# A change to a kernel

A Trainium2 kernel in Tile for eight cores. Each change is traced through the code before it is run; then its result is given, and at the end why.

## The inputs

From the reference program:

~~~python
kernel_name = 'mk_conv_preact_d2_conv_nhwc256_f69d02'
~~~

The reference program's inputs, by name, type and shape, before any split over the cores:

~~~text
x: bfloat16 [8, 64, 64, 256]
L0_conv_dw_w: bfloat16 [3, 3, 1, 256]
L0_conv_dw_b: bfloat16 [256]
L0_conv_om_w: bfloat16 [256, 864]
L0_conv_om_b: bfloat16 [864]
L0_conv_vp_w: bfloat16 [256, 256]
L0_conv_vp_b: bfloat16 [256]
L0_conv_op_w: bfloat16 [256, 256]
L1_conv_kernel: bfloat16 [3, 3, 256, 256]
L1_conv_bias: bfloat16 [256]
~~~

## The kernel

This version passes the check below. Parts that the changes do not touch are left out, as marked.

~~~python
from contextlib import ExitStack
import numpy as np
import concourse.bass as bass
import concourse.tile as tile
from concourse import mybir
from concourse.replica_groups import get_cc_xor_peer_info
BF = mybir.dt.bfloat16
F32 = mybir.dt.float32
U16 = mybir.dt.uint16
I32 = mybir.dt.int32
ALU = mybir.AluOpType
AF = mybir.ActivationFunctionType
AX = mybir.AxisListType
PSUM = bass.MemoryType.PSUM
def input_shard_spec():
    return {"x": (("core_a", "core_b", "hbm"), None, None, None)}
def _consts():
    ident = np.eye(128, dtype=np.float32)
    sh = np.zeros((128, 5, 64), np.float32)
    for i in range(2):
        for a in range(5):
            for p in range(64):
                q = p + a - 2
                if 0 <= q < 64:
                    sh[64 * i + p, a, q] = 1.0
    g8 = np.kron(np.eye(16, dtype=np.float32), np.ones((8, 8), np.float32))
    X = sum(np.eye(64, k=k, dtype=np.float32) for k in (-1, 0, 1))
    m0 = np.block([[X, X], [X, X]])
    z = np.zeros((64, 64), np.float32)
    mm = np.block([[z, z], [X, z]])
    mp = np.block([[z, X], [z, z]])
    e0 = np.zeros((128, 128), np.float32)
    e0[0, :] = 1.0
    e0[64, :] = 1.0
    cb = np.concatenate([ident, sh.reshape(128, 320), -sh.reshape(128, 320), e0], axis=1)
    cf = np.concatenate([g8, m0, mm, mp], axis=1)
    return cb.astype(np.float32), cf.astype(np.float32)
def _win(ap, dims, part=None):
    return bass.AP(tensor=ap.tensor, offset=ap.offset, ap=[part or list(ap.ap[0])] + [list(d) for d in dims])
def kernel(tc, ins, outs):
    nc = tc.nc
    out = outs[0]
    x = ins["x"][:, :, :, :].rearrange("n h w c -> (n h w) c").rearrange("(t p) c -> p t c", p=128)
    of = out[:, :, :, :].rearrange("n h w c -> n (h w) c")
    cb_np, cf_np = _consts()
    cb_d = nc.inline_tensor(cb_np, name="cb_tab")
    cf_d = nc.inline_tensor(cf_np, name="cf_tab")
    PE, ACT, DVE, POOL, SP = (
        mybir.EngineType.PE, mybir.EngineType.Activation, mybir.EngineType.DVE, mybir.EngineType.Pool, mybir.EngineType.SP,
    )
    with ExitStack() as top:
        P = lambda name, bufs=1, **kw: top.enter_context(tc.tile_pool(name=name, bufs=bufs, **kw))
        cpool = P("const")
        late = P("late")
        big = late.tile([128, 8, 2048], BF, name="big")
        xT = big[:].bitcast(F32).rearrange("p g (k n) -> p g k n", k=2)
        sums = late.tile([128, 2, 2, 8], F32, name="sums")
        viol = late.tile([128, 8, 3], F32, name="viol")
        neg1 = late.tile([128, 1], F32, name="neg1")
        nc.vector.memset(neg1[:], -1.0)
        warm = late.tile([128, 1], F32, name="warm")
        nc.scalar.activation(out=warm[:], in_=neg1[:], func=AF.Sqrt, scale=-1.0)
        cb = cpool.tile([128, 896], BF, name="cb")
        cf = cpool.tile([128, 512], F32, name="cf")
        ident = cb[:, 0:128]
        sh = cb[:, 128:448].rearrange("p (a q) -> p a q", a=5)
        shn = cb[:, 448:768].rearrange("p (a q) -> p a q", a=5)
        e0 = cb[:, 768:896]
        g8 = cf[:, 0:128]
        bm = [cf[:, 128:256], cf[:, 256:384], cf[:, 384:512]]
        ones = cpool.tile([128, 128], BF, name="ones")
        opw = cpool.tile([128, 2, 256], BF, name="opw")
        kb = cpool.tile([128, 9, 2, 256], BF, name="kb")
        alphab = cpool.tile([128, 256], F32, name="alphab")
        biasc = cpool.tile([128, 2], F32, name="biasc")
        with ExitStack() as l0:
            LP = lambda name, bufs=1, **kw: l0.enter_context(tc.tile_pool(name=name, bufs=bufs, **kw))
            per = LP("per")
            V = per.tile([128, 36, 256], BF, name="V")
            omw = per.tile([128, 4, 2, 27, 16], BF, name="omw")
            ombr = per.tile([128, 2, 27, 16], BF, name="ombr")
            xnp = per.tile([128, 2, 66, 66], BF, name="xnp")
            vpw = per.tile([128, 2, 8, 32], BF, name="vpw")
            vpbb = per.tile([128, 8, 32], BF, name="vpbb")
            diag = per.tile([128, 2, 9, 64], BF, name="diag")
            dwb = per.tile([128, 4], F32, name="dwb")
            with ExitStack() as pro:
                PP = lambda name, bufs=1, **kw: pro.enter_context(tc.tile_pool(name=name, bufs=bufs, **kw))
                pre = PP("pre")
                xR = pre.tile([128, 32, 256], BF, name="xR")
                omraw = pre.tile([128, 4, 864], BF, name="omraw")
                omb = pre.tile([128, 864], BF, name="omb")
                vpraw = pre.tile([128, 2, 256], BF, name="vpraw")
                rows = pre.tile([128, 256], BF, name="rows")
                vpb = pre.tile([128, 256], BF, name="vpb")
                dwc = pre.tile([128, 2, 11], F32, name="dwc")
                nc.gpsimd.dma_start(out=cb[:], in_=cb_d[:, :])
                nc.vector.memset(rows[:], 0.0)
                nc.sync.dma_start(out=rows[0:9, :], in_=ins["L0_conv_dw_w"][:, :, :, :].rearrange("a b o c -> (a b o) c"))
                nc.sync.dma_start(out=rows[9:10, :], in_=ins["L0_conv_dw_b"][:].rearrange("(o c) -> o c", o=1))
                nc.sync.dma_start(out=rows[10:11, :], in_=ins["L1_conv_bias"][:].rearrange("(o c) -> o c", o=1))
                for q in range(8):
                    nc.sync.dma_start(out=xR[:, 4 * q : 4 * q + 4, :], in_=x[:, 4 * q : 4 * q + 4, :])
                nc.vector.memset(omb[:], 0.0)
                nc.vector.memset(ones[:], 1.0)
# ... lines 106 to 126 left out
                with tc.tile_pool(name="ps0", bufs=1, space=PSUM) as ps0:
                    pR = ps0.tile([128, 2, 16], F32, name="pR")
                    for k in range(2):
                        nc.tensor.matmul(out=pR[:, k, 0:11], lhsT=rows[:, 128 * k : 128 * k + 128], rhs=ident[:, 0:11], start=True, stop=True)
                    pR2 = ps0.tile([128, 4], F32, name="pR2")
# ... lines 132 to 144 left out
                    bst = pre.tile([128, 2, 8, 6], F32, name="bst")
                    for q in range(8):
                        for k in range(2):
                            pt = ps0.tile([128, 512], BF, name="pt", bufs=4)
# ... lines 149 to 159 left out
                    mv1 = pre.tile([128, 2, 2], F32, name="mv1")
                    for k in range(2):
                        nc.vector.bn_aggr(out=mv1[:, k, :], in_=bst[:, k, :, :])
                    m21 = pre.tile([128, 2], F32, name="m21")
                    nc.vector.tensor_tensor(out=m21[:], in0=mv1[:, :, 0], in1=mv1[:, :, 0], op=ALU.mult)
                    nc.vector.tensor_tensor(out=mv1[:, :, 1], in0=mv1[:, :, 1], in1=m21[:], op=ALU.add)
                    rstd1 = pre.tile([128, 2], F32, name="rstd1")
                    nb1 = pre.tile([128, 2], F32, name="nb1")
                    pw = ps0.tile([128, 512], F32, name="pw")
                    for t in range(3):
                        nc.tensor.matmul(out=pw[:], lhsT=ident, rhs=big[:, 6:8, 768:1024], start=True, stop=True)
                    pg = ps0.tile([128, 4], F32, name="pg")
# ... lines 172 to 174 left out
                    mg = pre.tile([128, 2, 2], F32, name="mg")
# ... lines 176 to 199 left out
            def dw(r, k, pool, dst, off):
                pd = pool.tile([128, 2, 512], F32, name="po")
# ... lines 202 to 211 left out
                for i in range(2):
                    q = 2 * k + i
                    nc.scalar.activation(
                        out=dst[:, 2 * r : 2 * r + 2, off + 256 * q : off + 256 * q + 256], in_=pd[:, i, :].rearrange("p (g n) -> p g n", g=2),
                        func=AF.Identity, bias=dwb[:, q : q + 1], scale=1.0,
                    )
            with ExitStack() as mn:
                MP = lambda name, bufs=1, **kw: mn.enter_context(tc.tile_pool(name=name, bufs=bufs, reuse_waits="tile", **kw))
                w1 = MP("w1")
                w2 = MP("w2", 2)
                apool = MP("apool", 10)
                pso = MP("pso", 2, space=PSUM)
                psf = MP("psf", 1, space=PSUM)
                psm = MP("psm", 2, space=PSUM)
                mn.enter_context(tc.manual_schedule())
                st = [dict() for _ in range(9)]
                NP = lambda g, ax: (2, 2, 2, 1, 1)[ax] if g < 7 else 1
                def binarize():
                    pal = psm.tile([128, 256], F32, name="pm")
                    kf = kb[:].rearrange("p a b n -> p (a b) n")
                    for h in range(2):
                        T = w2.tile([128, 4, 4, 256], BF, name="Pt")
                        ka = _win(T[:, 0:1], [[256, 9], [1, 256]])
                        nc.vector.tensor_scalar(
                            out=ka.bitcast(U16), in0=kf[:, 9 * h : 9 * h + 9, :].bitcast(U16), scalar1=0x7FFF, scalar2=None, op0=ALU.bitwise_and
                        )
                        for t in range(9):
                            nc.tensor.matmul(
                                out=pal[:], lhsT=ones[:], rhs=_win(T[:, t // 4 : t // 4 + 1, t % 4, :], [[1, 256]]), start=(h + t == 0), stop=(h * 8 + t == 16)
                            )
                    nc.scalar.activation(out=alphab[:], in_=pal[:], func=AF.Copy, scale=4.0 / (2304.0 * 2304.0))
                def vrow(r):
                    pv = psm.tile([128, 2, 256], F32, name="pm")
                    hs, ps = ((1,), slice(64, 128)) if r < 0 else ((0,), slice(0, 64)) if r >= 32 else ((0, 1), slice(0, 128))
                    for d in range(2):
                        for k in range(2):
                            for h in hs:
                                nc.tensor.matmul(
                                    out=pv[64 * h : 64 * h + 64, d, :], lhsT=xnp[:, k, r + d + 1 + 32 * h, 1:65], rhs=vpw[:, k, :, :],
                                    start=(k == 0), stop=(k == 1), skip_group_check=True,
                                )
                    nc.vector.tensor_tensor(
                        out=V[ps, r + 2 : r + 4, :], in0=pv[ps, :, :],
                        in1=vpbb[ps].rearrange("p (o c) g -> p o (c g)", o=1).to_broadcast([ps.stop - ps.start, 2, 256]), op=ALU.add,
                    )
                def om(g, part):
                    D = st[g]
                    if part == 0:
                        D["M"] = w2.tile([128, 9, 4, 32], BF, name="Mm")
                        D["P"] = w2.tile([128, 18, 4, 32], BF, name="Pp")
                        D["N"] = w2.tile([128, 18, 4, 32], BF, name="Nn")
                        D["C"] = w2.tile([128, 9, 4, 32], BF, name="Cc")
                    u, gh = divmod(part, 2)
                    po = pso.tile([128, 2, 512], F32, name="po")
                    for q in range(5):
                        for j in range(2):
                            s = slice(64 * j, 64 * j + 64)
                            nc.tensor.matmul(
                                out=po[:, j, 0:432],
                                lhsT=big[s, g, 1024 + 256 * q + 128 * u : 1152 + 256 * q + 128 * u] if q < 4 else e0[s, :],
                                rhs=omw[s, q, gh, :, :] if q < 4 else ombr[s, gh, :, :], start=(q == 0), stop=(q == 4),
                            )
                    dst = lambda T: T[:].rearrange("p c (h u) g -> p h u c g", u=2)[:, :, u, :, 16 * gh : 16 * gh + 16]
                    src = lambda lo, hi: po[:, :, lo:hi].rearrange("p h (c g) -> p h c g", g=16)
                    nc.scalar.activation(out=dst(D["C"]), in_=src(0, 144), func=AF.Abs)
                    nc.scalar.activation(out=dst(D["N"]), in_=src(0, 288), func=AF.Relu, scale=-1.0)
                    if g == 0:
                        nc.vector.tensor_copy(out=dst(D["M"]), in_=src(288, 432))
                        nc.vector.tensor_scalar(out=dst(D["P"]), in0=src(0, 288), scalar1=0.0, scalar2=None, op0=ALU.max)
                    else:
                        nc.scalar.copy(out=dst(D["M"]), in_=src(288, 432))
                        nc.scalar.activation(out=dst(D["P"]), in_=src(0, 288), func=AF.Relu)
                fl = lambda T: T[:].rearrange("p c u g -> p (c u g)")
                def wp(g):
                    D = st[g]
                    Cy = fl(D["C"])
                    nc.vector.tensor_scalar(out=Cy, in0=Cy, scalar1=-1.0, scalar2=1.0, op0=ALU.mult, op1=ALU.add)
                    MY = w1.tile([128, 3, 9, 128], BF, name="MY")
                    for a, T in enumerate((fl(D["N"])[:, 0:1152], Cy, fl(D["P"])[:, 0:1152])):
                        nc.vector.tensor_tensor(out=MY[:, a, :, :].rearrange("p k n -> p (k n)"), in0=fl(D["M"]), in1=T, op=ALU.mult)
                    D["W"] = [MY]
                    for b, T in enumerate((D["N"], D["P"])):
                        W = w1.tile([128, 3, 9, 128], BF, name=f"W{b}")
                        nc.vector.tensor_tensor(
                            out=W[:].rearrange("p a k n -> p a (k n)"), in0=MY[:].rearrange("p a k n -> p a (k n)"),
                            in1=fl(T)[:, 1152:2304].rearrange("p (o n) -> p o n", o=1).to_broadcast([128, 3, 1152]), op=ALU.mult,
                        )
                        D["W"].append(W)
                def check(g, n):
                    D = st[g]
                    junk = w1.tile([128, 1152], BF, name="junk")
                    T = (fl(D["C"]), fl(D["N"])[:, 1152:2304], fl(D["P"])[:, 1152:2304])[n]
                    nc.scalar.activation(
                        out=junk[:], in_=T, func=AF.Relu, scale=1.0 if n else -1.0, bias=neg1[:, 0:1] if n else 0.0, accum_out=viol[:, g, n : n + 1]
                    )
                def ax_(g, ax):
                    D = st[g]
                    M1, Wn, Wp = D["W"]
                    pa = pso.tile([128, 2, 512], F32, name="po")
# ... lines 311 to 321 left out
                    A = apool.tile([128, 5, 2, 2, 32], BF, name="A")
# ... lines 323 to 327 left out
                def prod(g, ax, pool):
                    D = st[g]
# ... lines 330 to 334 left out
                    T = w2.tile([128, 2, 4, 256], BF, name="Pq") if pool else w2.tile([128, 4, 4, 256], BF, name="Pt")
# ... lines 336 to 342 left out
                def fin(g, ax, pool):
                    D = st[g]
                    if "pf" not in D:
                        D["pf"], D["n"] = psf.tile([128, 2, 512], F32, name="pf"), 0
# ... lines 347 to 356 left out
                def out0(g):
                    D = st[g]
                    D["oG"] = w1.tile([128, 4, 256], BF, name="oG")
                    nc.scalar.copy(out=D["oG"][:].rearrange("p u c -> p (u c)"), in_=D["pf"][:].rearrange("p h n -> p (h n)"))
                def out1(g):
                    D = st[g]
                    oG = D["oG"]
                    pt = psm.tile([128, 2, 4, 128], BF, name="pm")
                    for k in range(2):
                        for hu in range(4):
                            nc.tensor.transpose(out=pt[:, k, hu, :], in_=oG[:, hu, 128 * k : 128 * k + 128], identity=ident)
                    D["oT"] = w1.tile([128, 2, 512], BF, name="oT")
                    nc.scalar.copy(out=D["oT"][:].rearrange("p k n -> p (k n)"), in_=pt[:].rearrange("p k u n -> p (k u n)"))
                def out2(g):
                    D = st[g]
                    pxs = []
                    for co in range(2):
                        px = psm.tile([128, 512], F32, name="pm")
                        nc.tensor.matmul(out=px[:], lhsT=ident, rhs=big[:, g, 512 * co : 512 * co + 512], start=True, stop=False)
                        for k in range(2):
                            nc.tensor.matmul(out=px[:], lhsT=opw[:, k, 128 * co : 128 * co + 128], rhs=D["oT"][:, k, :], start=False, stop=(k == 1))
                        pxs.append(px)
                    for co in range(2):
                        nc.scalar.activation(out=xT[:, g, co, :], in_=pxs[co][:], func=AF.Copy, accum_out=sums[:, 0, co, g : g + 1])
                def sq(g):
                    for co in range(2):
                        junk = w1.tile([128, 1152], BF, name="junk")
                        nc.scalar.activation(out=junk[:, 0:512], in_=xT[:, g, co, :], func=AF.Square, accum_out=sums[:, 1, co, g : g + 1])
# ... lines 385 to 401 left out
                for g in range(8):
                    n1, n2 = g + 1 < 8, g + 2 < 8
                    for ax in range(5):
                        prod(g, ax, True)
                    if g == 0:
                        for ax in range(3):
                            prod(g, ax, False)
                    elif n1:
                        wp(g + 1)
                    seq = "o0 t d o1 o2 x p0 a0 f0 v0 o3 f1 a1 q c0 v1 p1 f2 a2 c1 p2 a3 c2 f3 p3 a4 p4 f4"
                    if g == 0:
                        seq = "m0 f0 m1 f1 p0 m2 f2 m3 p1 b w s d o0 p2 o1 a0 v0 o2 a1 c0 v1 a2 c1 o3 a3 c2 f3 p3 a4 p4 f4"
                    elif g == 7:
                        seq = "t f0 f1 p0 x q v0 f2 v1 p1 p2 f3 p3 p4 f4"
                    if g > 0:
                        out0(g - 1)
                        for ax in range(2):
                            prod(g, ax, False)
                    for it in seq.split():
                        n = int(it[1]) if len(it) > 1 else 0
                        if it[0] == "o" and n2:
                            om(g + 2, n)
                        elif it[0] == "m":
                            om(g + 1, n)
                        elif it[0] == "s":
                            nc.vector.tensor_scalar(out=kb[:], in0=kb[:], scalar1=0.0, scalar2=0.5, op0=ALU.is_gt, op1=ALU.subtract)
                        elif it[0] == "w":
                            wp(g + 1)
                        elif it[0] == "b":
                            binarize()
                        elif it[0] == "t" and g > 0:
                            out1(g - 1)
                        elif it[0] == "x" and g > 0:
                            out2(g - 1)
                        elif it[0] == "q" and g > 0:
                            sq(g - 1)
                        elif it[0] == "d" and g < 4:
                            dw(2 + g // 2, g % 2, pso, big, 1024)
                        elif it[0] == "p":
                            fin(g, n, True)
                        elif it[0] == "f":
                            fin(g, n, False)
                        elif it[0] == "a" and n1:
                            ax_(g + 1, n)
                        elif it[0] == "c" and n1:
                            check(g + 1, n)
                        elif it[0] == "v":
                            if n1:
                                vrow(4 * g + 6 + 2 * n)
                            for ax in ((2,), (3, 4))[n] if g else ((3,), (4,))[n]:
                                prod(g, ax, False)
                out0(7)
# ... lines 454 to 456 left out
            with ExitStack() as sl:
                SP_ = lambda name, bufs=1, **kw: sl.enter_context(tc.tile_pool(name=name, bufs=bufs, **kw))
                vt = SP_("vt")
                vp = SP_("vp", space=PSUM)
                vs = vt.tile([128, 1], F32, name="vs")
                vi = vt.tile([1, 1], I32, name="vi")
                nc.vector.tensor_reduce(out=vs[:], in_=viol[:].rearrange("p a b -> p (a b)"), axis=AX.X, op=ALU.add)
                pv_ = vp.tile([1, 1], F32, name="pv_")
                nc.tensor.matmul(out=pv_[:], lhsT=vs[:], rhs=neg1[:], start=True, stop=True)
                nc.vector.tensor_scalar(out=vi[:], in0=pv_[:], scalar1=0.0, scalar2=None, op0=ALU.is_lt)
                flag = nc.values_load(vi[0:1, 0:1], min_val=0, max_val=1)
                with tc.If(flag > 0, preferred_fallthrough_block=False):
                    _general(nc, tc, ins, x, dw, xnp, V, omw, ombr, e0, opw, ident, xT, sums)
        with ExitStack() as l1:
            LP = lambda name, bufs=1, **kw: l1.enter_context(tc.tile_pool(name=name, bufs=bufs, reuse_waits="tile", **kw))
            q1 = LP("q1")
            hp = q1.tile([128, 3, 2, 66, 64], BF, name="hp")
            ab = q1.tile([128, 2, 4096], BF, name="ab")
            xb = q1.tile([128, 2, 4096], BF, name="xb")
            Kc = q1.tile([128, 32], F32, name="Kc")
            recv = [q1.tile([128, 7, 4, 256], BF, name=f"recv{i}") for i in range(4)]
            nc.vector.memset(hp[:, :, :, 0:66:65, :], -0.5)
            nc.vector.memset(hp[:, 0, :, 1:65, 0:1], -0.5)
            nc.vector.memset(hp[:, 2, :, 1:65, 63:64], -0.5)
            st2 = q1.tile([128, 4], F32, name="st2")
            mean2 = q1.tile([128, 2], F32, name="mean2")
            nmean2 = q1.tile([128, 2], F32, name="nmean2")
            rstd2 = q1.tile([128, 2], F32, name="rstd2")
            ms2 = q1.tile([128, 2], F32, name="ms2")
            rs2 = q1.tile([128, 2, 2], BF, name="rs2")
            beta = q1.tile([128, 34], F32, name="beta")
            nc.vector.memset(beta[:], 0.0)
            ps2 = LP("ps2", 1, space=PSUM)
            q2 = LP("q2", 3)
            psc = LP("psc", 5, space=PSUM)
            psr = LP("psr", 2, space=PSUM)
            nc.vector.tensor_reduce(out=st2[:].rearrange("p (a b) -> p a b", a=2), in_=sums[:], axis=AX.X, op=ALU.add)
            psm2 = ps2.tile([128, 128], F32, name="psm2")
            pg2, pb, pk = psm2[:, 0:4], psm2[:, 32:96].rearrange("p (t n) -> p t n", n=2), psm2[:, 96:128]
            nc.tensor.matmul(out=pg2, lhsT=g8, rhs=st2[:], start=True, stop=True)
            nc.vector.tensor_scalar(out=mean2[:], in0=pg2[:, 0:2], scalar1=1.0 / 32768.0, scalar2=None, op0=ALU.mult)
            nc.vector.tensor_scalar(out=nmean2[:], in0=pg2[:, 0:2], scalar1=-1.0 / 32768.0, scalar2=None, op0=ALU.mult)
            nc.vector.tensor_scalar(out=ms2[:], in0=pg2[:, 2:4], scalar1=1.0 / 32768.0, scalar2=None, op0=ALU.mult)
            xv = lambda k, rc: xT[:, 4 * (rc % 2) : 4 * (rc % 2) + 4, k, 256 * (rc // 2) : 256 * (rc // 2) + 256]
            for rc in range(4):
                rr = slice(1 + 16 * rc, 17 + 16 * rc)
                for k in range(2):
                    nc.vector.tensor_scalar(
                        out=hp[:, 1, k, rr, :].rearrange("p (g y) x -> p g (y x)", y=4), in0=xv(k, rc),
                        scalar1=mean2[:, k : k + 1], scalar2=0.5, op0=ALU.is_gt, op1=ALU.subtract,
                    )
                nc.vector.tensor_copy(out=hp[:, 0, :, rr, 1:64], in_=hp[:, 1, :, rr, 0:63])
                nc.gpsimd.tensor_copy(out=hp[:, 2, :, rr, 0:63], in_=hp[:, 1, :, rr, 1:64])
                for k in range(2):
                    nc.scalar.activation(
                        out=ab[:, k, 1024 * rc : 1024 * rc + 1024].rearrange("p (g n) -> p g n", g=4), in_=xv(k, rc),
                        func=AF.Abs, bias=nmean2[:, k : k + 1],
                    )
            _rstd(nc, q1, mean2[:], ms2[:], rstd2, 1e-5, "b")
            nc.vector.tensor_copy(out=rs2[:, :, 0], in_=rstd2[:])
            nc.vector.tensor_tensor(out=rs2[:, :, 1], in0=rstd2[:], in1=rs2[:, :, 0], op=ALU.subtract)
            for t in range(32):
                for k in range(2):
                    nc.tensor.matmul(
                        out=pb[:, t, :], lhsT=ab[:, k, 128 * t : 128 * t + 128], rhs=rs2[:, k, :], start=(k == 0), stop=(k == 1), skip_group_check=True
                    )
            nc.vector.tensor_reduce(out=beta[:, 1:33], in_=pb, axis=AX.X, op=ALU.add)
            for n, o in ((0, 1), (1, 0), (2, 2)):
                nc.tensor.matmul(out=pk, lhsT=bm[n], rhs=beta[:, o : o + 32], start=(n == 0), stop=(n == 2))
            nc.vector.tensor_copy(out=Kc[:], in_=pk)
            groups = [list(range(8))]
            cc = None
            for pc_i in range(8):
                Y = q2.tile([128, 4, 256], BF, name="Y")
                for k in range(2):
                    o, h = 2 * (pc_i % 4), 256 * (pc_i // 4)
                    nc.vector.tensor_scalar(
                        out=xb[:, k, 512 * pc_i : 512 * pc_i + 512].rearrange("p (g n) -> p g n", g=2), in0=xT[:, o : o + 2, k, h : h + 256],
                        scalar1=biasc[:, k : k + 1], scalar2=None, op0=ALU.add,
                    )
                for tt in range(0, 4, 2):
                    t0 = 4 * pc_i + tt
                    pc = psc.tile([128, 2, 256], F32, name="pc")
                    for d in range(2):
                        n = 0
                        for ky in range(3):
                            for kx in range(3):
                                for k in range(2):
                                    y0 = 2 * (t0 + d) + ky
                                    nc.tensor.matmul(
                                        out=pc[:, d, :], lhsT=hp[:, kx, k, y0 : y0 + 2, :], rhs=kb[:, 3 * ky + kx, k, :],
                                        start=(n == 0), stop=(n == 17), skip_group_check=True,
                                    )
                                    n += 1
                    pr = psr.tile([128, 2, 256], BF, name="pr")
                    for d in range(2):
                        for k in range(2):
                            c0 = 128 * (t0 + d)
                            nc.tensor.transpose(out=pr[:, d, 128 * k : 128 * k + 128], in_=xb[:, k, c0 : c0 + 128], identity=ident)
                    tmp = q2.tile([128, 2, 256], F32, name="tmp")
                    for d in range(2):
                        nc.vector.scalar_tensor_tensor(
                            out=tmp[:, d, :], in0=pc[:, d, :], scalar=Kc[:, t0 + d : t0 + d + 1], in1=alphab[:], op0=ALU.mult, op1=ALU.mult
                        )
                    nc.vector.tensor_tensor(out=Y[:, tt : tt + 2, :], in0=tmp[:], in1=pr[:], op=ALU.add)
                if pc_i % 4 == 0:
                    if cc is not None:
                        ctx.__exit__(None, None, None)
                    ctx = tc.collective(replica_groups=groups, shared_outs=[r[:] for r in recv], sems=4, stream="ab"[pc_i // 4])
                    cc = ctx.__enter__()
                sem, rb = cc.sems[pc_i % 4], recv[pc_i % 4]
                rows_of = lambda r: of[r, 512 * pc_i : 512 * pc_i + 512, :].rearrange("(t p) c -> p t c", p=128)
                inc = {}
                for arm in tc.SwitchCoreId([POOL], n=128):
                    me = arm.logical % 8
                    if me == 0:
                        if pc_i % 4 == 0:
                            cc.wait_entry_barrier(synchronizes=[r[:] for r in recv])
                        continue
                    pi = get_cc_xor_peer_info(arm.logical, me, node_id_4=arm.node_id_4)
                    cc.remote_dma(
                        rb[:, me - 1, :, :], Y[:], remote_sem=sem, pid=pi.peer_pid, routing_id=pi.peer_routing_id, dma_engine_mask=pi.peer_dma_mask
                    )
                    inc[me] = bin(pi.peer_dma_mask).count("1")
                for arm in tc.SwitchCoreId([POOL, SP], n=128):
                    if arm.logical % 8 == 0:
                        nc.sync.dma_start(out=rows_of(0), in_=Y[:])
                        cc.wait_inc(sem, sum(inc.values()), acquire=[rb[:]])
                        for r in range(1, 8):
                            nc.sync.dma_start(out=rows_of(r), in_=rb[:, r - 1, :, :])
            ctx.__exit__(None, None, None)
def _rstd(nc, sb, mean, meansq, rstd, eps, tag):
    v = sb.tile([128, 2], F32, name="var" + tag)
    nc.vector.tensor_tensor(out=v[:], in0=mean, in1=mean, op=ALU.mult)
    nc.vector.tensor_tensor(out=v[:], in0=meansq, in1=v[:], op=ALU.subtract)
    nc.vector.tensor_scalar(out=v[:], in0=v[:], scalar1=0.0, scalar2=eps, op0=ALU.max, op1=ALU.add)
    nc.vector.reciprocal(out=v[:], in_=v[:])
    nc.scalar.activation(out=rstd[:], in_=v[:], func=AF.Sqrt)
def _general(nc, tc, ins, x, dw, xnp, V, omw, ombr, e0, opw, ident, xT, sums):
    PAD, VW = 66, 196
    with ExitStack() as es:
        SB = lambda name, bufs=1, **kw: es.enter_context(tc.tile_pool(name=name, bufs=bufs, **kw))
        sb = SB("gsb")
        ps = SB("gps", space=PSUM)
        vd = nc.dram_tensor("gen_v", [VW, VW, 256], BF)
        md = nc.dram_tensor("gen_m", [128, 1], F32)
        vd = vd[:, :, :]
        md = md[:, :]
        zero = sb.tile([128, 9604], BF, name="zero")
        nc.vector.memset(zero[:], 0.0)
        vf = vd.rearrange("r x c -> (r x c)").rearrange("(b p f) -> b p f", b=8, p=128)
        for b in range(8):
            nc.sync.dma_start(out=vf[b], in_=zero[:])
        for h in range(2):
            nc.sync.dma_start(
                out=vd[PAD + 32 * h : PAD + 32 * h + 32, PAD : PAD + 64, :].rearrange("r x c -> x r c"), in_=V[64 * h : 64 * h + 64, 2:34, :]
            )
        xq = sb.tile([128, 8, 1024], BF, name="xq")
# ... lines 615 to 617 left out
        one = sb.tile([128, 1], F32, name="one")
        nc.vector.memset(one[:], 1.0)
        O = sb.tile([128, 27, 4, 32], F32, name="O")
        ty = sb.tile([128, 9, 128], F32, name="ty")
        tx = sb.tile([128, 9, 128], F32, name="tx")
        A = sb.tile([128, 128], F32, name="A")
        Vs = sb.tile([128, 4, 256], BF, name="Vs")
        pr = sb.tile([128, 4, 256], F32, name="pr")
        acc = sb.tile([128, 4, 256], F32, name="acc")
        accb = sb.tile([128, 4, 256], BF, name="accb")
        mx = sb.tile([128, 2], F32, name="mx")
        mr = sb.tile([1, 128], F32, name="mr")
        lim = sb.tile([1, 4], F32, name="lim")
        limi = sb.tile([1, 4], I32, name="limi")
        limf = sb.tile([1, 4], F32, name="limf")
        start = sb.tile([128, 1], F32, name="start")
        ny = sb.tile([128, 1], F32, name="ny")
        nx = sb.tile([128, 1], F32, name="nx")
        onesf = sb.tile([1, 128], F32, name="onesf")
        nc.vector.memset(onesf[:], 1.0)
        oT = sb.tile([128, 2, 512], BF, name="oT")
        xs = sb.tile([128, 4, 256], BF, name="xs")
        xr = sb.tile([128, 2, 512], BF, name="xr")
        ob = lambda c: O[:, c : c + 9, :, :].rearrange("p k u g -> p k (u g)")
        for g in range(8):
            for part in range(4):
                u, gh = divmod(part, 2)
                po = ps.tile([128, 2, 512], F32, name="po")
# ... lines 646 to 669 left out
            pst = ps.tile([128, 1], F32, name="pst")
# ... lines 671 to 703 left out
            pt = ps.tile([128, 2, 4, 128], BF, name="pt")
# ... lines 705 to 711 left out
            pt2 = ps.tile([128, 2, 4, 128], BF, name="pt")
# ... lines 713 to 716 left out
            for co in range(2):
                px = ps.tile([128, 512], F32, name="px")
# ... lines 719 to 724 left out
~~~

## The check

Each version is built for the chip and then run in the instruction-level simulator with its race detector on. The run must end, and the outputs must be finite and agree with the reference within bounds. A version can fail by a data race, a semaphore race, a deadlock, NaN or inf, wrong values, a read of memory that it has not written, or a refusal by the build. The simulator fills memory that was never written with NaN and refuses most reads of bytes that still belong to an earlier tile. Tile gives a tile its slot at its first write; tiles of one tag take their slots in the order in which the code first writes them, while other ready work may be reordered; a deadlock over slots is found when the kernel is built.

## Change 1, to the kernel above

~~~diff
--- before.py
+++ after.py
@@ -25,8 +25,8 @@
                     sh[64 * i + p, a, q] = 1.0
     g8 = np.kron(np.eye(16, dtype=np.float32), np.ones((8, 8), np.float32))
     X = sum(np.eye(64, k=k, dtype=np.float32) for k in (-1, 0, 1))
-    m0 = np.block([[X, X], [X, X]])
     z = np.zeros((64, 64), np.float32)
+    m0 = np.block([[X, z], [z, X]])
     mm = np.block([[z, z], [X, z]])
     mp = np.block([[z, X], [z, z]])
     e0 = np.zeros((128, 128), np.float32)
@@ -71,6 +71,7 @@
         ones = cpool.tile([128, 128], BF, name="ones")
         opw = cpool.tile([128, 2, 256], BF, name="opw")
         kb = cpool.tile([128, 9, 2, 256], BF, name="kb")
+        kb2 = cpool.tile([128, 3, 2, 256], BF, name="kb2")
         alphab = cpool.tile([128, 256], F32, name="alphab")
         biasc = cpool.tile([128, 2], F32, name="biasc")
         with ExitStack() as l0:
@@ -240,6 +241,17 @@
                                 out=pal[:], lhsT=ones[:], rhs=_win(T[:, t // 4 : t // 4 + 1, t % 4, :], [[1, 256]]), start=(h + t == 0), stop=(h * 8 + t == 16)
                             )
                     nc.scalar.activation(out=alphab[:], in_=pal[:], func=AF.Copy, scale=4.0 / (2304.0 * 2304.0))
+                def signs():
+                    nc.vector.tensor_scalar(out=kb[:], in0=kb[:], scalar1=0.0, scalar2=0.5, op0=ALU.is_gt, op1=ALU.mult)
+                    nc.vector.tensor_scalar(out=kb[:], in0=kb[:], scalar1=0.25, scalar2=None, op0=ALU.subtract)
+                    T = w2.tile([128, 4, 4, 256], BF, name="Pt")
+                    fk = lambda z: z.rearrange("p a b n -> p (a b n)")
+                    k0, k1, k2, u = fk(kb[:, 0:3]), fk(kb[:, 3:6]), fk(kb[:, 6:9]), _win(T[:, 0:1], [[1, 1536]])
+                    nc.vector.tensor_tensor(out=u, in0=k0, in1=k2, op=ALU.add)
+                    nc.vector.tensor_tensor(out=fk(kb2[:]), in0=u, in1=k1, op=ALU.subtract)
+                    nc.vector.tensor_tensor(out=k1, in0=u, in1=k1, op=ALU.add)
+                    for z in (k0, k2):
+                        nc.vector.tensor_scalar(out=z, in0=z, scalar1=2.0, scalar2=None, op0=ALU.mult)
                 def vrow(r):
                     pv = psm.tile([128, 2, 256], F32, name="pm")
                     hs, ps = ((1,), slice(64, 128)) if r < 0 else ((0,), slice(0, 64)) if r >= 32 else ((0, 1), slice(0, 128))
@@ -424,7 +436,7 @@
                         elif it[0] == "m":
                             om(g + 1, n)
                         elif it[0] == "s":
-                            nc.vector.tensor_scalar(out=kb[:], in0=kb[:], scalar1=0.0, scalar2=0.5, op0=ALU.is_gt, op1=ALU.subtract)
+                            signs()
                         elif it[0] == "w":
                             wp(g + 1)
                         elif it[0] == "b":
@@ -470,120 +482,158 @@
         with ExitStack() as l1:
             LP = lambda name, bufs=1, **kw: l1.enter_context(tc.tile_pool(name=name, bufs=bufs, reuse_waits="tile", **kw))
             q1 = LP("q1")
-            hp = q1.tile([128, 3, 2, 66, 64], BF, name="hp")
-            ab = q1.tile([128, 2, 4096], BF, name="ab")
-            xb = q1.tile([128, 2, 4096], BF, name="xb")
-            Kc = q1.tile([128, 32], F32, name="Kc")
-            recv = [q1.tile([128, 7, 4, 256], BF, name=f"recv{i}") for i in range(4)]
-            nc.vector.memset(hp[:, :, :, 0:66:65, :], -0.5)
-            nc.vector.memset(hp[:, 0, :, 1:65, 0:1], -0.5)
-            nc.vector.memset(hp[:, 2, :, 1:65, 63:64], -0.5)
+            q2 = LP("q2", 2)
+            q3 = LP("q3", 3)
+            hk = q1.tile([128, 2, 66, 66], BF, name="hk")
+            T = q1.tile([128, 2, 4, 32, 66], BF, name="T")
+            Kc = q1.tile([128, 2, 16], F32, name="Kc")
+            recv = [q1.tile([128, 7, 4, 256], BF, name=f"recv{i}") for i in range(3)]
+            nc.vector.memset(hk[:, :, 0:66:65, :], -0.5)
+            nc.vector.memset(hk[:, :, 1:65, 0:66:65], -0.5)
             st2 = q1.tile([128, 4], F32, name="st2")
             mean2 = q1.tile([128, 2], F32, name="mean2")
             nmean2 = q1.tile([128, 2], F32, name="nmean2")
             rstd2 = q1.tile([128, 2], F32, name="rstd2")
             ms2 = q1.tile([128, 2], F32, name="ms2")
             rs2 = q1.tile([128, 2, 2], BF, name="rs2")
-            beta = q1.tile([128, 34], F32, name="beta")
+            beta = q1.tile([128, 2, 18], F32, name="beta")
             nc.vector.memset(beta[:], 0.0)
             ps2 = LP("ps2", 1, space=PSUM)
-            q2 = LP("q2", 3)
-            psc = LP("psc", 5, space=PSUM)
-            psr = LP("psr", 2, space=PSUM)
+            psc = LP("psc", 3, space=PSUM)
+            psr = LP("psr", 1, space=PSUM)
             nc.vector.tensor_reduce(out=st2[:].rearrange("p (a b) -> p a b", a=2), in_=sums[:], axis=AX.X, op=ALU.add)
             psm2 = ps2.tile([128, 128], F32, name="psm2")
-            pg2, pb, pk = psm2[:, 0:4], psm2[:, 32:96].rearrange("p (t n) -> p t n", n=2), psm2[:, 96:128]
+            pg2, pb, pk = psm2[:, 0:4], psm2[:, 32:96].rearrange("p (t i n) -> p t i n", n=2, i=2), psm2[:, 96:128].rearrange("p (i t) -> p i t", i=2)
             nc.tensor.matmul(out=pg2, lhsT=g8, rhs=st2[:], start=True, stop=True)
             nc.vector.tensor_scalar(out=mean2[:], in0=pg2[:, 0:2], scalar1=1.0 / 32768.0, scalar2=None, op0=ALU.mult)
             nc.vector.tensor_scalar(out=nmean2[:], in0=pg2[:, 0:2], scalar1=-1.0 / 32768.0, scalar2=None, op0=ALU.mult)
             nc.vector.tensor_scalar(out=ms2[:], in0=pg2[:, 2:4], scalar1=1.0 / 32768.0, scalar2=None, op0=ALU.mult)
-            xv = lambda k, rc: xT[:, 4 * (rc % 2) : 4 * (rc % 2) + 4, k, 256 * (rc // 2) : 256 * (rc // 2) + 256]
-            for rc in range(4):
-                rr = slice(1 + 16 * rc, 17 + 16 * rc)
+            def hrows(g0, n):
                 for k in range(2):
                     nc.vector.tensor_scalar(
-                        out=hp[:, 1, k, rr, :].rearrange("p (g y) x -> p g (y x)", y=4), in0=xv(k, rc),
+                        out=hk[:, k, 1:65, 1:65].rearrange("p (h g y) x -> p h g y x", h=2, y=4)[:, :, g0 : g0 + n],
+                        in0=xT[:, g0 : g0 + n, k, :].rearrange("p g (h y x) -> p h g y x", h=2, x=64),
                         scalar1=mean2[:, k : k + 1], scalar2=0.5, op0=ALU.is_gt, op1=ALU.subtract,
                     )
-                nc.vector.tensor_copy(out=hp[:, 0, :, rr, 1:64], in_=hp[:, 1, :, rr, 0:63])
-                nc.gpsimd.tensor_copy(out=hp[:, 2, :, rr, 0:63], in_=hp[:, 1, :, rr, 1:64])
-                for k in range(2):
-                    nc.scalar.activation(
-                        out=ab[:, k, 1024 * rc : 1024 * rc + 1024].rearrange("p (g n) -> p g n", g=4), in_=xv(k, rc),
-                        func=AF.Abs, bias=nmean2[:, k : k + 1],
-                    )
+            def trans(t0, n):
+                d = lambda k, i: _win(hk[:, k, 2 * t0 + i, :], [[32 * 66, 2], [2 * 66, n], [1, 66]])
+                for j, (a, b, op) in enumerate(((0, 2, ALU.subtract), (1, 2, ALU.add), (2, 1, ALU.subtract), (3, 1, ALU.subtract))):
+                    for k in range(2):
+                        (nc.gpsimd if j == 3 and t0 > 2 else nc.vector).tensor_tensor(
+                            out=T[:, k, j, :, :].rearrange("p (h t) x -> p h t x", h=2)[:, :, t0 : t0 + n, :], in0=d(k, a), in1=d(k, b), op=op
+                        )
+            hrows(0, 1)
+            trans(0, 1)
+            hrows(1, 1)
+            trans(1, 2)
+            hrows(2, 2)
+            trans(3, 4)
             _rstd(nc, q1, mean2[:], ms2[:], rstd2, 1e-5, "b")
             nc.vector.tensor_copy(out=rs2[:, :, 0], in_=rstd2[:])
             nc.vector.tensor_tensor(out=rs2[:, :, 1], in0=rstd2[:], in1=rs2[:, :, 0], op=ALU.subtract)
-            for t in range(32):
+            for g in range(8):
+                ab = q2.tile([128, 2, 4, 2, 64], BF, name="ab")
                 for k in range(2):
+                    nc.scalar.activation(
+                        out=ab[:, k], in_=xT[:, g, k, :].rearrange("p (h r x) -> p r h x", h=2, x=64), func=AF.Abs, bias=nmean2[:, k : k + 1]
+                    )
+                for r in range(4):
+                    for k in range(2):
+                        nc.tensor.matmul(
+                            out=pb[:, 2 * g + r // 2, r % 2, :], lhsT=ab[:, k, r].rearrange("p h x -> p (h x)"), rhs=rs2[:, k, :],
+                            start=(k == 0), stop=(k == 1), skip_group_check=True,
+                        )
+            nc.vector.tensor_reduce(out=beta[:, :, 1:17], in_=pb.rearrange("p t i n -> p i t n"), axis=AX.X, op=ALU.add)
+            bd, mm, mp = bm
+            for i, terms in enumerate((
+                ((bd, 0, 1, 16), (bd, 1, 1, 16), (bd, 1, 0, 16), (mp, 1, 16, 1)), ((bd, 1, 1, 16), (bd, 0, 1, 16), (bd, 0, 2, 16), (mm, 0, 1, 1)),
+            )):
+                for n, (m, s_, o, w) in enumerate(terms):
+                    c = 15 if w == 1 and i else 0
                     nc.tensor.matmul(
-                        out=pb[:, t, :], lhsT=ab[:, k, 128 * t : 128 * t + 128], rhs=rs2[:, k, :], start=(k == 0), stop=(k == 1), skip_group_check=True
-                    )
-            nc.vector.tensor_reduce(out=beta[:, 1:33], in_=pb, axis=AX.X, op=ALU.add)
-            for n, o in ((0, 1), (1, 0), (2, 2)):
-                nc.tensor.matmul(out=pk, lhsT=bm[n], rhs=beta[:, o : o + 32], start=(n == 0), stop=(n == 2))
+                        out=pk[:, i, c : c + w], lhsT=m, rhs=beta[:, s_, o : o + w], start=(n == 0), stop=(n >= 2), skip_group_check=True
+                    )
             nc.vector.tensor_copy(out=Kc[:], in_=pk)
             groups = [list(range(8))]
             cc = None
-            for pc_i in range(8):
-                Y = q2.tile([128, 4, 256], BF, name="Y")
+            U = lambda j, kx, k: (kb[:, kx, k, :], kb[:, 3 + kx, k, :], kb2[:, kx, k, :], kb[:, 6 + kx, k, :])[j]
+            pieces = [(2 * n, 2) for n in range(7)] + [(14, 1), (15, 1)]
+            for pc_i, (p0, npair) in enumerate(pieces):
+                Y = q3.tile([128, 2, 2, 256], BF, name="Y")
+                xb = q2.tile([128, 2, 4, 2, 64], BF, name="xb")
+                r0 = 2 * (p0 % 2)
                 for k in range(2):
-                    o, h = 2 * (pc_i % 4), 256 * (pc_i // 4)
-                    nc.vector.tensor_scalar(
-                        out=xb[:, k, 512 * pc_i : 512 * pc_i + 512].rearrange("p (g n) -> p g n", g=2), in0=xT[:, o : o + 2, k, h : h + 256],
-                        scalar1=biasc[:, k : k + 1], scalar2=None, op0=ALU.add,
-                    )
-                for tt in range(0, 4, 2):
-                    t0 = 4 * pc_i + tt
-                    pc = psc.tile([128, 2, 256], F32, name="pc")
-                    for d in range(2):
+                    nc.scalar.activation(
+                        out=xb[:, k, 0 : 2 * npair], in_=xT[:, p0 // 2, k, :].rearrange("p (h r x) -> p r h x", h=2, x=64)[:, r0 : r0 + 2 * npair],
+                        func=AF.Identity, bias=biasc[:, k : k + 1],
+                    )
+                for tp in range(npair):
+                    pc = psc.tile([128, 2, 2, 256], F32, name="pc")
+                    for j, (bank, half) in enumerate(((0, 0), (1, 0), (1, 1), (0, 1))):
                         n = 0
-                        for ky in range(3):
-                            for kx in range(3):
-                                for k in range(2):
-                                    y0 = 2 * (t0 + d) + ky
+                        for kx in range(3):
+                            for k in range(2):
+                                for a in range(2):
                                     nc.tensor.matmul(
-                                        out=pc[:, d, :], lhsT=hp[:, kx, k, y0 : y0 + 2, :], rhs=kb[:, 3 * ky + kx, k, :],
-                                        start=(n == 0), stop=(n == 17), skip_group_check=True,
+                                        out=pc[64 * a : 64 * a + 64, bank, half, :], lhsT=T[:, k, j, 16 * a + p0 + tp, kx : kx + 64], rhs=U(j, kx, k),
+                                        start=(n == 0), stop=(n == 5), skip_group_check=True,
                                     )
-                                    n += 1
+                                n += 1
+                    if p0 + tp == 1:
+                        hrows(4, 2)
+                        trans(7, 4)
+                    if p0 + tp == 4:
+                        hrows(6, 2)
+                        trans(11, 5)
                     pr = psr.tile([128, 2, 256], BF, name="pr")
-                    for d in range(2):
+                    for i in range(2):
                         for k in range(2):
-                            c0 = 128 * (t0 + d)
-                            nc.tensor.transpose(out=pr[:, d, 128 * k : 128 * k + 128], in_=xb[:, k, c0 : c0 + 128], identity=ident)
+                            nc.tensor.transpose(
+                                out=pr[:, i, 128 * k : 128 * k + 128], in_=xb[:, k, 2 * tp + i].rearrange("p h x -> p (h x)"), identity=ident
+                            )
+                    ev = q2.tile([128, 2, 256], F32, name="ev")
+                    nc.scalar.copy(out=ev[:, 0, :], in_=pc[:, 1, 1, :])
+                    od = q2.tile([128, 2, 256], F32, name="od")
+                    nc.vector.tensor_tensor(out=od[:, 0, :], in0=pc[:, 1, 0, :], in1=ev[:, 0, :], op=ALU.add)
+                    nc.vector.tensor_tensor(out=od[:, 1, :], in0=pc[:, 1, 0, :], in1=ev[:, 0, :], op=ALU.subtract)
+                    nc.vector.tensor_tensor(out=od[:], in0=od[:], in1=pc[:, 0, :, :], op=ALU.add)
                     tmp = q2.tile([128, 2, 256], F32, name="tmp")
-                    for d in range(2):
+                    for i in range(2):
                         nc.vector.scalar_tensor_tensor(
-                            out=tmp[:, d, :], in0=pc[:, d, :], scalar=Kc[:, t0 + d : t0 + d + 1], in1=alphab[:], op0=ALU.mult, op1=ALU.mult
+                            out=tmp[:, i, :], in0=od[:, i, :], scalar=Kc[:, i, p0 + tp : p0 + tp + 1], in1=alphab[:], op0=ALU.mult, op1=ALU.mult
                         )
-                    nc.vector.tensor_tensor(out=Y[:, tt : tt + 2, :], in0=tmp[:], in1=pr[:], op=ALU.add)
-                if pc_i % 4 == 0:
+                    nc.vector.tensor_tensor(out=Y[:, tp, :, :], in0=tmp[:], in1=pr[:], op=ALU.add)
+                if pc_i % 3 == 0:
                     if cc is not None:
                         ctx.__exit__(None, None, None)
-                    ctx = tc.collective(replica_groups=groups, shared_outs=[r[:] for r in recv], sems=4, stream="ab"[pc_i // 4])
+                    ctx = tc.collective(replica_groups=groups, shared_outs=[r[:] for r in recv], sems=3, stream="abc"[pc_i // 3])
                     cc = ctx.__enter__()
-                sem, rb = cc.sems[pc_i % 4], recv[pc_i % 4]
-                rows_of = lambda r: of[r, 512 * pc_i : 512 * pc_i + 512, :].rearrange("(t p) c -> p t c", p=128)
+                sem, rb = cc.sems[pc_i % 3], recv[pc_i % 3]
+                nt = 2 * npair
+                dest = lambda r, a: of[r, 2048 * a + 128 * p0 : 2048 * a + 128 * p0 + 128 * npair, :].rearrange("(r x) c -> x r c", x=64)
                 inc = {}
                 for arm in tc.SwitchCoreId([POOL], n=128):
                     me = arm.logical % 8
                     if me == 0:
-                        if pc_i % 4 == 0:
+                        if pc_i % 3 == 0:
                             cc.wait_entry_barrier(synchronizes=[r[:] for r in recv])
                         continue
                     pi = get_cc_xor_peer_info(arm.logical, me, node_id_4=arm.node_id_4)
                     cc.remote_dma(
-                        rb[:, me - 1, :, :], Y[:], remote_sem=sem, pid=pi.peer_pid, routing_id=pi.peer_routing_id, dma_engine_mask=pi.peer_dma_mask
+                        rb[:, me - 1, 0:nt, :], Y[:, 0:npair, :, :].rearrange("p t i c -> p (t i) c"), remote_sem=sem, pid=pi.peer_pid,
+                        routing_id=pi.peer_routing_id, dma_engine_mask=pi.peer_dma_mask,
                     )
                     inc[me] = bin(pi.peer_dma_mask).count("1")
                 for arm in tc.SwitchCoreId([POOL, SP], n=128):
                     if arm.logical % 8 == 0:
-                        nc.sync.dma_start(out=rows_of(0), in_=Y[:])
+                        for a in range(2):
+                            nc.sync.dma_start(out=dest(0, a), in_=Y[64 * a : 64 * a + 64, 0:npair, :, :].rearrange("x t i c -> x (t i) c"))
                         cc.wait_inc(sem, sum(inc.values()), acquire=[rb[:]])
                         for r in range(1, 8):
-                            nc.sync.dma_start(out=rows_of(r), in_=rb[:, r - 1, :, :])
+                            for a in range(2):
+                                nc.sync.dma_start(
+                                    out=dest(r, a), in_=rb[64 * a : 64 * a + 64, r - 1, 0:nt, :]
+                                )
             ctx.__exit__(None, None, None)
 def _rstd(nc, sb, mean, meansq, rstd, eps, tag):
     v = sb.tile([128, 2], F32, name="var" + tag)
~~~

### Trace

1. The diff, in order.
   - `_consts`: `m0` becomes block diagonal.
   - `kb2` [128,3,2,256] BF joins `cpool`.
   - `signs()` replaces the one-line threshold. It takes one `Pt` tile from `w2` and rewrites `kb`.
   - The tail drops `hp`, the whole-image `ab` and `xb`, and one `recv`. It adds `hk` [128,2,66,66], `T` [128,2,4,32,66], and new shapes for `beta` and `Kc`.
   - `psc` becomes 3 slots and `psr` 1. `pc` becomes [128,2,2,256].
   - `hrows` and `trans` fill `hk` and `T`. `ab` and `xb` become small per-use tiles.
   - Pieces become seven of two row pairs and two of one. There are 3 semaphores on streams a, b, c, and half-image stores.

2. Space. `kb2` adds 3·2·256·2 = 3072 B. The printed tiles live in `mn` are `late` (about 33 KB), `per` (about 48 KB), the constants (about 18 KB), `w1` (about 27 KB), `w2` twice 26112 B, and `apool` 12800 B. That is near 192 KB, against 208 KiB usable. In the tail `hk` 17424 + `T` 33792 + `recv` 43008 is less than the removed `hp`, `ab`, `xb` and fourth `recv`. PSUM: a `pc` is 4096 B = 2 banks, so 3 slots take 6; with `psr` 1 and `ps2` 1, exactly 8 banks are used.

3. `signs()` arithmetic. `is_gt` then mult 0.5 gives 0 or 0.5; subtracting 0.25 gives ±0.25. `u = k0 + k2`, `kb2 = u - k1`, then `k1 = u + k1`, then `k0` and `k2` doubled to ±0.5. With taps g = ±0.5 these are (g0−g1+g2)/2, (g0+g1+g2)/2, g0 and g2, all exact in bf16. `kb2` reads `k1` before it is overwritten. `u` spans 1536 of the 4096 elements of `Pt`.

4. Does `signs()` spoil the raw weights that `binarize()` needs, or block on a slot? In `seq` for g = 0, `b` comes before `w s`, so the abs reads precede. The new `Pt` waits for `binarize`'s first `ka`, whose nine matmuls follow its write and need nothing from `signs`. The printed lines give no cycle; `prod` and `fin` are partly left out.

5. The transform. `trans` makes j0 = d0−d2, j1 = d1+d2, j2 = d2−d1, j3 = d3−d1. The products land in `pc` at (0,0), (1,0), (1,1), (0,1). `od[:,0] = m1 + m2`, `od[:,1] = m1 − m2`, then `pc[:, 0, :, :]` adds m0 to the even row and m3 to the odd one. With j3 = d3−d1 the odd row is m1 − m2 + m3, correct. The ACT copy to `ev` keeps each VectorE add to a single PSUM input.

6. Flags in `pc`. Each j runs its six steps to the end before another j starts in that bank; `a` = 0 and 1 write quadrants 0–1 and 2–3. A later `start` in the same bank clears bits, and the Trainium skill's PSUM page says the data stay. Finished halves survive.

7. Are the rows that `trans` reads written before it reads them? `hrows(g0, n)` writes, for h = 0 and 1, padded rows 1 + 32h + 4·g0 through 32h + 4·(g0+n). The call `hrows(0, 1)` therefore writes rows 1..4 and 33..36. The memsets write rows 0 and 65 whole, and columns 0 and 65 of rows 1..64.

8. `trans(0, 1)` follows, with `d = ... _win(hk[:, k, 2 * t0 + i, :], [[32 * 66, 2], [2 * 66, n], [1, 66]])`. For t0 = 0 and n = 1 it reads rows i and 32 + i. For h = 0: rows 0, 1, 2, 3, all written. For h = 1: rows 32, 33, 34, 35. Row 32 is used by j = 0, as `d(k, 0)` in `d0 − d2`.

9. Who writes row 32? It is image row 31: the lower edge of the upper half, h = 0, g = 7, y = 3. In `hrows` only `g0 + n > 7` reaches it, and that is `hrows(6, 2)`, issued in the piece loop at `p0 + tp == 4`. At `trans(0, 1)` only row 32's columns 0 and 65 hold −0.5; columns 1..64 have no writer yet. The read is earlier in program order, so Tile would order the later write after it, not before. No schedule repairs this.

10. The other boundary. `trans(11, 5)` reads for h = 0 up to row 2·15 + 3 = 33, written by `hrows(0, 1)`, and for h = 1 up to row 65, the memset. The middle calls: `trans(1, 2)` reads to row 7 with rows to 8 written; `trans(3, 4)` to 15 of 16; `trans(7, 4)` to 23 of 24. Only the half seam at the top is wrong.

11. Consequence. `hk` is a fresh `q1` tile, on unwritten bytes or bytes of released tiles, so `T[:, k, 0, 16, 1:65]` is made from a refused or NaN-filled read. That T row feeds `a` = 1, pair 0 of piece 0, and is never recomputed.

12. `Kc`. `beta` is [p, i, 18] with zeros at columns 0 and 17. The even rows take `mp` from column 16 into t = 0, and the odd rows take `mm` from column 1 into t = 15. This handles the seam between halves correctly, unlike step 8. `pb` is reduced before the `pk` matmuls, whose `start` would clear only bits.

13. Pieces: 7·2 + 1 + 1 = 16 pairs. For `p0` = 14, `r0` = 0; for 15, `r0` = 2, within 4 rows. Collectives open at 0, 3, 6 on streams a, b, c, with one increment set per semaphore in each. Stores of 128·`npair` pixels per half match `Y`. No earlier failure appears here.

14. Operands. The `hrows` access patterns have up to four free dims before merging, two of which merge on each side; the Trainium skill names a 4-D operand layout, so a refusal is unlikely though not excluded. GpSimd's `trans` share is SBUF to SBUF.

15. Weighing. The read of `hk` row 32 in `trans(0, 1)` is certain on every schedule and precedes any output. Wrong values would follow from it, but the read itself comes first. The forecast is a read of memory not yet written, or still another tile's, with a build refusal over access dims as a small alternative.

Verdict before the run: it reads memory that it has not written, or goes out of bounds (chance of passing: 3 in 100).

### Result

The version read memory that it had not written, or went out of bounds.

~~~text
concourse.bass_interp.WorkerFailure: Worker process crashed during simulation: 1 (exit code 1), 2 (exit code 1), 3 (exit code 1), 4 (exit code 1), 5 (exit code 1), 6 (exit code 1), 7 (exit code 1), 8 (exit code 1)
Worker 1 raised RuntimeError: Attempt to read data for sbuf tensor hk_6173 (id: 301) accessed memory that's potentially conflicting with
- V_118 (line 80, id: 19)
(The other workers' errors are in this exception's `raised`, and on stderr.)
~~~

## Trying a fix

Steps 8 and 9 found this fault. `hk_6173` is the tail's `hk`; its unwritten row 32 still belongs to `V_118` (id 19, line 80), so `trans(0, 1)` is refused. A repair must threshold image row 31 into that row first; every other `trans` call is covered.

~~~diff
--- before.py
+++ after.py
@@ -523,4 +523,9 @@
                             out=T[:, k, j, :, :].rearrange("p (h t) x -> p h t x", h=2)[:, :, t0 : t0 + n, :], in0=d(k, a), in1=d(k, b), op=op
                         )
+            for k in range(2):
+                nc.vector.tensor_scalar(
+                    out=hk[:, k, 32, 1:65], in0=xT[:, 7, k, 192:256],
+                    scalar1=mean2[:, k : k + 1], scalar2=0.5, op0=ALU.is_gt, op1=ALU.subtract,
+                )
             hrows(0, 1)
             trans(0, 1)
~~~

Image row 31 is g = 7, h = 0, y = 3, which is `xT[:, 7, k, 192:256]`. Both channel halves now reach padded row 32 before `trans(0, 1)`. `hrows(6, 2)` later rewrites it with equal values, ordered after the read, and no space is added. The build already passed. The transform, `Kc` and stores recount correctly; the remaining risk is a hidden fault in the third collective stream or in the numerical bounds. Chance of passing: 86 in 100.

The patched version passed the check.

The pass confirms that one missing row stopped the run, and that nothing it hid, the third stream included, fails the check. The patch cures the fault and keeps the whole change; its price is that row 32 is thresholded twice. "Its unwritten row 32" is too wide: `hk[:, :, 1:65, 0:66:65]` had already filled columns 0 and 65. The patched version was not run on a chip.

## Why change 1 failed

Most reads must find their bytes last written through the same tile, earlier in program order; Tile makes a later writer wait for the read, never the reverse. The rule comes from the check, the order from the code. Before the change the loop `for rc in range(4)` filled all image rows of `hp` ahead of the first convolution matmul. A chip would be harmed: stale bytes would enter `T` and stay there (not run).

The trace in hindsight. Steps 7 to 9 decided it. Step 11 left open whether the bytes were unwritten or a released tile's; the message settles that they still counted as an earlier tile's. It names no instruction, but the patched version adds only the early write of that row, so the read in `trans(0, 1)` is the one refused.

Step 2 holds but is loose: it counts the three kept `recv` on the new side only, though both versions hold them, and it leaves out the small per-use tiles of the new tail, such as `ev` and `od`. Step 4 rested on `prod` and `fin`, partly left out, and step 14 left a refusal open; the simulator ran, so the build accepted both the slots and the access patterns. The pass also bears out the arithmetic of steps 3, 5 and 12 within the check's bounds.

To carry over. When a buffer is filled in chunks and a stencil reads chunks as they come, list for each chunk every row that it reads, in each half, and find an earlier write of each, the rows across a seam included.
